# PSUM bank assignment of the MLP blocks over the transpose banks, and the filler matmuls' wait count

A Trainium2 kernel in raw Bass, reviewed for correctness before it was run.

## The reference

~~~python
import numpy as np
import jax
import jax.numpy as jnp
def _softmax(x, axis=-1):
    return jax.nn.softmax(x, axis=axis)
def _gelu(x):
    return jax.nn.gelu(x, approximate=True)
def _silu(x):
    return jax.nn.silu(x)
def _sigmoid(x):
    return jax.nn.sigmoid(x)
def _layernorm(x, axis=-1, eps=1e-05):
    m = jnp.mean(x, axis=axis, keepdims=True)
    v = jnp.var(x, axis=axis, keepdims=True)
    return (x - m) / jnp.sqrt(v + eps)
def _scatter_add(tgt, idx, src, axis=0):
    return tgt.at[idx].add(src)
def _segment_sum(src, seg, n):
    return jax.ops.segment_sum(src, seg, n)
kernel_name = 'mk_dlrm_tower_d1_rec_r8_6b107f'
def setup_inputs(seed: int=0):
    np.random.seed(seed)
    _w = jnp.asarray
    def _rec_inputs():
        import jax
        import jax.numpy as jnp
        _tk = jax.random.key(seed)
        ids = jnp.stack([jax.random.randint(jax.random.fold_in(_tk, 200 + f), (512,), 0, v, jnp.int32) for f, v in enumerate([125000, 12500, 1000, 12500, 1000, 1250, 1000, 12500, 1250, 1250, 12500, 1250, 1250, 1000, 1000, 1250, 1250, 1000, 1000, 12500, 1250, 12500, 12500, 1000, 1000, 1250])], axis=1)
        tbl_0 = 0.05 * jax.random.normal(jax.random.fold_in(_tk, 500 + 0), (125000, 128), jnp.float32)
        tbl_1 = 0.05 * jax.random.normal(jax.random.fold_in(_tk, 500 + 1), (12500, 128), jnp.float32)
        tbl_2 = 0.05 * jax.random.normal(jax.random.fold_in(_tk, 500 + 2), (1000, 128), jnp.float32)
        tbl_3 = 0.05 * jax.random.normal(jax.random.fold_in(_tk, 500 + 3), (12500, 128), jnp.float32)
        tbl_4 = 0.05 * jax.random.normal(jax.random.fold_in(_tk, 500 + 4), (1000, 128), jnp.float32)
        tbl_5 = 0.05 * jax.random.normal(jax.random.fold_in(_tk, 500 + 5), (1250, 128), jnp.float32)
        tbl_6 = 0.05 * jax.random.normal(jax.random.fold_in(_tk, 500 + 6), (1000, 128), jnp.float32)
        tbl_7 = 0.05 * jax.random.normal(jax.random.fold_in(_tk, 500 + 7), (12500, 128), jnp.float32)
        tbl_8 = 0.05 * jax.random.normal(jax.random.fold_in(_tk, 500 + 8), (1250, 128), jnp.float32)
        tbl_9 = 0.05 * jax.random.normal(jax.random.fold_in(_tk, 500 + 9), (1250, 128), jnp.float32)
        tbl_10 = 0.05 * jax.random.normal(jax.random.fold_in(_tk, 500 + 10), (12500, 128), jnp.float32)
        tbl_11 = 0.05 * jax.random.normal(jax.random.fold_in(_tk, 500 + 11), (1250, 128), jnp.float32)
        tbl_12 = 0.05 * jax.random.normal(jax.random.fold_in(_tk, 500 + 12), (1250, 128), jnp.float32)
        tbl_13 = 0.05 * jax.random.normal(jax.random.fold_in(_tk, 500 + 13), (1000, 128), jnp.float32)
        tbl_14 = 0.05 * jax.random.normal(jax.random.fold_in(_tk, 500 + 14), (1000, 128), jnp.float32)
        tbl_15 = 0.05 * jax.random.normal(jax.random.fold_in(_tk, 500 + 15), (1250, 128), jnp.float32)
        tbl_16 = 0.05 * jax.random.normal(jax.random.fold_in(_tk, 500 + 16), (1250, 128), jnp.float32)
        tbl_17 = 0.05 * jax.random.normal(jax.random.fold_in(_tk, 500 + 17), (1000, 128), jnp.float32)
        tbl_18 = 0.05 * jax.random.normal(jax.random.fold_in(_tk, 500 + 18), (1000, 128), jnp.float32)
        tbl_19 = 0.05 * jax.random.normal(jax.random.fold_in(_tk, 500 + 19), (12500, 128), jnp.float32)
        tbl_20 = 0.05 * jax.random.normal(jax.random.fold_in(_tk, 500 + 20), (1250, 128), jnp.float32)
        tbl_21 = 0.05 * jax.random.normal(jax.random.fold_in(_tk, 500 + 21), (12500, 128), jnp.float32)
        tbl_22 = 0.05 * jax.random.normal(jax.random.fold_in(_tk, 500 + 22), (12500, 128), jnp.float32)
        tbl_23 = 0.05 * jax.random.normal(jax.random.fold_in(_tk, 500 + 23), (1000, 128), jnp.float32)
        tbl_24 = 0.05 * jax.random.normal(jax.random.fold_in(_tk, 500 + 24), (1000, 128), jnp.float32)
        tbl_25 = 0.05 * jax.random.normal(jax.random.fold_in(_tk, 500 + 25), (1250, 128), jnp.float32)
        _rk = jax.random.fold_in(_tk, 7)
        r_dense_features = -0.000520686 + 1.00062 * jax.random.normal(jax.random.fold_in(_rk, 101), (512, 128), jnp.float32)
        W_top1 = 0.0405887 * jax.random.normal(jax.random.fold_in(_tk, 801), (607, 512), jnp.float32)
        W_top2 = 0.0441942 * jax.random.normal(jax.random.fold_in(_tk, 802), (512, 256), jnp.float32)
        W_top3 = 0.0625 * jax.random.normal(jax.random.fold_in(_tk, 803), (256, 1), jnp.float32)
        b_top1 = jnp.zeros((512,), jnp.float32)
        b_top2 = jnp.zeros((256,), jnp.float32)
        return (r_dense_features, ids, tbl_0, tbl_1, tbl_2, tbl_3, tbl_4, tbl_5, tbl_6, tbl_7, tbl_8, tbl_9, tbl_10, tbl_11, tbl_12, tbl_13, tbl_14, tbl_15, tbl_16, tbl_17, tbl_18, tbl_19, tbl_20, tbl_21, tbl_22, tbl_23, tbl_24, tbl_25, W_top1, b_top1, W_top2, b_top2, W_top3)
    r_dense_features, ids, tbl_0, tbl_1, tbl_2, tbl_3, tbl_4, tbl_5, tbl_6, tbl_7, tbl_8, tbl_9, tbl_10, tbl_11, tbl_12, tbl_13, tbl_14, tbl_15, tbl_16, tbl_17, tbl_18, tbl_19, tbl_20, tbl_21, tbl_22, tbl_23, tbl_24, tbl_25, W_top1, b_top1, W_top2, b_top2, W_top3 = _rec_inputs()
    def _L0_rec_setup():
        import jax, jax.numpy as jnp
        import numpy as np
        B, F, D = (2048, 26, 128)
        key = jax.random.key(seed)
        k1, k2 = jax.random.split(key)
        dense_features = jax.random.normal(k1, (B, D), dtype=jnp.float32)
        sparse_values = jax.random.normal(k2, (B, F, D), dtype=jnp.float32)
        return {'dense_features': dense_features, 'sparse_values': sparse_values}
    _L0_rec_all = _L0_rec_setup()
    _L0_rec_in = {k: v for k, v in _L0_rec_all.items() if k in ()}
    del _L0_rec_all
    return {'r_dense_features': r_dense_features, 'ids': ids, 'tbl_0': tbl_0, 'tbl_1': tbl_1, 'tbl_2': tbl_2, 'tbl_3': tbl_3, 'tbl_4': tbl_4, 'tbl_5': tbl_5, 'tbl_6': tbl_6, 'tbl_7': tbl_7, 'tbl_8': tbl_8, 'tbl_9': tbl_9, 'tbl_10': tbl_10, 'tbl_11': tbl_11, 'tbl_12': tbl_12, 'tbl_13': tbl_13, 'tbl_14': tbl_14, 'tbl_15': tbl_15, 'tbl_16': tbl_16, 'tbl_17': tbl_17, 'tbl_18': tbl_18, 'tbl_19': tbl_19, 'tbl_20': tbl_20, 'tbl_21': tbl_21, 'tbl_22': tbl_22, 'tbl_23': tbl_23, 'tbl_24': tbl_24, 'tbl_25': tbl_25, 'W_top1': W_top1, 'b_top1': b_top1, 'W_top2': W_top2, 'b_top2': b_top2, 'W_top3': W_top3}
def reference(r_dense_features, ids, tbl_0, tbl_1, tbl_2, tbl_3, tbl_4, tbl_5, tbl_6, tbl_7, tbl_8, tbl_9, tbl_10, tbl_11, tbl_12, tbl_13, tbl_14, tbl_15, tbl_16, tbl_17, tbl_18, tbl_19, tbl_20, tbl_21, tbl_22, tbl_23, tbl_24, tbl_25, W_top1, b_top1, W_top2, b_top2, W_top3):
    import jax
    import jax.numpy as jnp
    def _L0_rec_ref(dense_features, sparse_values):
        import jax, jax.numpy as jnp
        import numpy as np
        B, F, D = (2048, 26, 128)
        sd = jnp.einsum('bfd,bd->bf', sparse_values, dense_features)
        ss = jnp.einsum('bfd,bgd->bfg', sparse_values, sparse_values)
        iu, ju = jnp.triu_indices(F, k=1)
        pairs = ss[:, iu, ju]
        return jnp.concatenate([dense_features, sd, pairs], axis=1)
    e = jnp.stack([tbl_0[ids[:, 0]], tbl_1[ids[:, 1]], tbl_2[ids[:, 2]], tbl_3[ids[:, 3]], tbl_4[ids[:, 4]], tbl_5[ids[:, 5]], tbl_6[ids[:, 6]], tbl_7[ids[:, 7]], tbl_8[ids[:, 8]], tbl_9[ids[:, 9]], tbl_10[ids[:, 10]], tbl_11[ids[:, 11]], tbl_12[ids[:, 12]], tbl_13[ids[:, 13]], tbl_14[ids[:, 14]], tbl_15[ids[:, 15]], tbl_16[ids[:, 16]], tbl_17[ids[:, 17]], tbl_18[ids[:, 18]], tbl_19[ids[:, 19]], tbl_20[ids[:, 20]], tbl_21[ids[:, 21]], tbl_22[ids[:, 22]], tbl_23[ids[:, 23]], tbl_24[ids[:, 24]], tbl_25[ids[:, 25]]], axis=1)
    z = _L0_rec_ref(r_dense_features, e)
    z = z.reshape(z.shape[0], -1)
    h = jnp.concatenate([z, r_dense_features], axis=1)
    h = jnp.maximum(h @ W_top1 + b_top1, 0.0)
    h = jnp.maximum(h @ W_top2 + b_top2, 0.0)
    y = h @ W_top3
    return y
_drawn_inputs = setup_inputs
def setup_inputs(seed=0):
    import zlib
    import numpy as np
    out = dict(_drawn_inputs(seed))
    spreads = {'b_top1': (0.0, 0.1), 'b_top2': (0.0, 0.1)}
    factors = {}
    for name, (base, spread) in spreads.items():
        noise = np.random.default_rng([zlib.crc32(name.encode()), seed]).standard_normal(out[name].shape)
        drawn = base * np.exp(spread * noise) if base else spread * noise
        out[name] = jnp.asarray(drawn.astype(out[name].dtype))
    for name, factor in factors.items():
        out[name] = (out[name] * factor).astype(out[name].dtype)
    return out
~~~

## The kernel before

This version failed with a data race:

~~~text
PsumBankConflict: PSUM bank conflict (core 0): PE WRITE(turn_ps1) and the earlier Activation READ(turn_ps1) both use PSUM bank 1, partitions 0-31, and nothing orders them: the earlier instruction is Activation instruction #65 and engine PE is only synchronized with Activation instructions through #63. Two engines may not access one 2048-byte PSUM bank within the same 32-partition quadrant at the same time, reads included and whether or not their bytes overlap (here partitions 0-127 on Activation and 0-127 on PE): the bank is one single-ported RAM per partition and the hardware does not arbitrate. On trn2 the NEFF runs to completion and NRT reports TRAINIUM_NC_ERROR_TYPE_PSUM_COLLISION (NRT_EXEC_COMPLETED_WITH_ERR, code 1004), a colliding read can return corrupted data and a colliding Activation or DVE write is mostly dropped; measured for every pairing of a PE write, an Activation read or write and a DVE read or write in one block, clean across quadrants and across banks. Order the two with a semaphore wait, or put them on different banks. (neuron-cc's scheduler fences such pairs, in a pass concourse does not run; Tile serializes the accesses to each PSUM bank.)
Prior Instruction I-425 : ACT Activation wait:S[turned]>=11 out=[dt.float32@vecs_set+10776:[[14336, 128], [28, 128], [1, 3]]] in=[dt.float32@turn_ps1_set:[[512, 128], [1, 128], [128, 3]], 0, 1, 0] func=ActivationFunctionType.Copy  update:S[vecs_moved]++1
[cut]
~~~

~~~python
from contextlib import ExitStack
import numpy as np
import concourse.bass as bass
from concourse import mybir
F32 = mybir.dt.float32
F32R = mybir.dt.float32r
I32 = mybir.dt.int32
I16 = mybir.dt.int16
ALU = mybir.AluOpType
ACT = mybir.ActivationFunctionType
P = 128
BATCH, DIM, FIELDS = 512, 128, 26
TILES = BATCH // P
SLOTS = FIELDS + 1
HALF = (SLOTS - 1) // 2
ETS = SLOTS + 1
H1, H2 = 512, 256
ONEHOT = [2, 4, 6, 13, 14, 17, 18, 23, 24, 5, 8, 9, 11]
CHUNKS = [8, 8, 8, 8, 8, 8, 8, 8, 8, 10, 10, 10, 10]
NOH = len(ONEHOT)
CH_MAX = max(CHUNKS)
ROW_COLS = CH_MAX
GATHERED = [f for f in range(FIELDS) if f not in ONEHOT]
GROUP = [2, 4, 4, 3]
GROUPS = len(GROUP)
GROUP_AT = [sum(GROUP[:i]) for i in range(GROUPS + 1)]
DENSE_SLOT = 1
SET_SLOT = [0, 2, 4, 6, 8, 10, 12]
GROUP_SLOT = [14, 16, 20, 24]
BY_DVE = [(2, 1), (2, 2), (2, 3), (3, 0), (3, 1)]
BY_PE = [(t, i) for t in range(TILES) for i in range(GROUPS) if (t, i) not in BY_DVE]
PE_GROUPS = [sum(u <= t for u, _ in BY_PE) for t in range(TILES)]
DVE_GROUPS = [sum(u <= t for u, _ in BY_DVE) for t in range(TILES)]
assert GROUP_AT[-1] == len(GATHERED) and SLOTS % 2 == 1
RAWS = 3
SETS = [[0], [1, 2], [3, 4], [5, 6], [7, 8], [9, 10], [11, 12]]
SET_COUNT = len(SETS)
def unit_columns(u):
    n = [CHUNKS[j] for j in SETS[u // 2]]
    half, rest = min(n) // 2, (min(n) + max(n)) // 2
    cs = [*range(half), *range(min(n), rest)] if u % 2 == 0 else [*range(half, min(n)), *range(rest, max(n))]
    return [(c, s) for c in cs for s in range(len(n)) if c < n[s]]
UNITS = 2 * SET_COUNT
COLS = [unit_columns(u) for u in range(UNITS)]
COLS_MAX = max(len(q) for q in COLS)
MARKS = [[(c, [x for x, _ in q].index(c), [s for x, s in q if x == c][0], [x for x, _ in q].count(c))
          for c in sorted({x for x, _ in q})] for q in COLS]
TURN_BANKS = 3
PAUSES = (41, 43)
PARTS = 8
ACT_MARKS = [0, 0, 1, 1, 1, 1, 0, 1, 1, 1, 1, 1, 1, 1]
ACT_AT = [3, 3, 3, 3, 3, 3, 3, 3, 3, 3, 4, 4, 4, 4]
def by_act(u, m):
    return ACT_AT[u] <= m < ACT_AT[u] + ACT_MARKS[u]
DVE_MARKS = [len(MARKS[u]) - ACT_MARKS[u] for u in range(UNITS)]
NEAR = SLOTS - HALF
ZCH = 3
ZF = SLOTS // ZCH
ZK = ZF * HALF
AHEAD = ZF + HALF
BLK = 32
QUADS = P // BLK
NT1, NT2 = H1 // P, H2 // P
FROM = [0, 2 * P, 3 * P]
SIZE = [2 * P, P, P]
PLACE = [0, 0, P]
BLOCKS = len(SIZE)
def slot_fields():
    at = {DENSE_SLOT: 0}
    for slot, fields in zip(SET_SLOT, SETS):
        at.update({slot + s: 1 + ONEHOT[j] for s, j in enumerate(fields)})
    at.update({GROUP_SLOT[i] + k: 1 + GATHERED[GROUP_AT[i] + k] for i in range(GROUPS) for k in range(GROUP[i])})
    return [at[slot] for slot in range(SLOTS)]
def w1_pair_rows():
    of = slot_fields()
    rows = []
    for f in range(SLOTS):
        for step in range(1, HALF + 1):
            a, b = sorted((of[f], of[(f + step) % SLOTS]))
            if a == 0:
                rows.append(DIM + b - 1)
            else:
                i, j = a - 1, b - 1
                rows.append(DIM + FIELDS + i * FIELDS - i * (i + 1) // 2 + j - i - 1)
    return rows
def dlrm_tower(nc, ids, ids_oh, dense_t, oh_tables, tables, w1_pairs, w1_dense, w2, w3, b1, b2, ident, rows, out):
    ctx = ExitStack()
    with ctx:
        def sb(name, shape, dt=F32):
            return ctx.enter_context(nc.sbuf_tensor(name, shape, dt))
        def psum(name, shape):
            return ctx.enter_context(nc.psum_tensor(name, shape, F32))
        def sem(name):
            return ctx.enter_context(nc.semaphore(name))
        ids_sb = sb("ids_sb", [P, TILES * FIELDS], I32)
        ids_bc = sb("ids_bc", [P, NOH, BATCH], I16)
        ident_sb = sb("ident_sb", [P, P])
        rows_sb = sb("rows_sb", [P, 2 * ROW_COLS + 1])
        raw = sb("raw", [P, RAWS, COLS_MAX * DIM])
        hi = sb("hi", [P, 2, COLS_MAX * DIM], F32R)
        lo = sb("lo", [P, 2, COLS_MAX * DIM], F32R)
        onehot = sb("onehot", [P, 2, COLS_MAX * BATCH], F32R)
        dist = sb("dist", [P, 2 * BATCH])
        vecs = sb("vecs", [P, BATCH, ETS])
        dense = sb("dense", [P, BATCH])
        got = sb("got", [P, TILES, len(GATHERED), DIM])
        zfull = sb("zfull", [P, SLOTS + HALF, BLK])
        pairs = sb("pairs", [P, SLOTS, HALF])
        zt = sb("zt", [ZK, ZCH, 2 * P])
        w1p_sb = sb("w1p_sb", [ZK, ZCH, H1])
        w1d_sb = sb("w1d_sb", [P, 2, H1])
        w2_sb = sb("w2_sb", [P, NT1, H2])
        w3_sb = sb("w3_sb", [P, NT2])
        b1_sb = sb("b1_sb", [P, NT1])
        b2_sb = sb("b2_sb", [P, NT2])
        h1 = sb("h1", [P, NT1, 2 * P])
        h2 = dist[:].rearrange("p (m b) -> p m b", m=NT2)
        y_sb = sb("y_sb", [P, TILES])
        turn_ps = [psum(f"turn_ps{i}", [P, 512]) for i in range(TURN_BANKS)]
        gram_banks = psum("gram_ps", [P, 2, 512])
        gram_ps = gram_banks[:].rearrange("p s (b g) -> p (s b) g", g=BLK)
        zt_ps = psum("zt_ps", [P, 512])
        h1_banks = psum("h1_ps", [P, 2, 512])
        h1_ps = [h1_banks[:, i, :] for i in range(2)]
        set_banks = [h1_banks, gram_banks]
        banks_of = [h1_ps, h1_ps, turn_ps[1:3]]
        h1_at = [[banks_of[g][n // 2][:, n % 2 * SIZE[g]:(n % 2 + 1) * SIZE[g]] for n in range(NT1)] for g in range(BLOCKS)]
        h2_at = [[banks_of[g][m][:, 0:SIZE[g]] for m in range(NT2)] for g in range(BLOCKS)]
        y_ps = zt_ps[:, ZCH * P:ZCH * P + TILES]
        zt0_ps = turn_ps[0][0:ZK, 0:P]
        blank = sem("blank")
        ids_in = sem("ids_in")
        rows_in = sem("rows_in")
        bc_in = [sem(f"bc_in{k}") for k in range(SET_COUNT)]
        table_in = [sem(f"table_in{u}") for u in range(UNITS)]
        table0_in = sem("table0_in")
        ident_in = sem("ident_in")
        dense_in = sem("dense_in")
        weights_in = sem("weights_in")
        dense_moved = sem("dense_moved")
        gathered = [[sem(f"gathered{t}_{i}") for i in range(GROUPS)] for t in range(TILES)]
        hi_ready = sem("hi_ready")
        lo_ready = sem("lo_ready")
        oh_dve = sem("oh_dve")
        dist_ready = sem("dist_ready")
        oh_act = sem("oh_act")
        looked_up = sem("looked_up")
        fixed_ready = sem("fixed_ready")
        turned = sem("turned")
        vecs_moved = sem("vecs_moved")
        dve_turned = sem("dve_turned")
        gram_done = sem("gram_done")
        z_ready = sem("z_ready")
        near_ready = sem("near_ready")
        pairs_ready = sem("pairs_ready")
        zt_done = sem("zt_done")
        zt_ready = sem("zt_ready")
        zt0_ready = sem("zt0_ready")
        w1_summed = sem("w1_summed")
        h1_done = sem("h1_done")
        h1a_ready = sem("h1a_ready")
        h1b_ready = sem("h1b_ready")
        h2_done = sem("h2_done")
        h2_ready = sem("h2_ready")
        h2_far_ready = sem("h2_far_ready")
        y_done = sem("y_done")
        y_ready = sem("y_ready")
        out_done = sem("out_done")
        def walk(f0, f1):
            z = zfull[:]
            return bass.AP(z.tensor, z.offset + BLK + (BLK + 1) * f0, [z.ap[0], [BLK + 1, f1 - f0], [BLK, HALF]])
        def width(u):
            return len(COLS[u]) * DIM
        def dve_marks(u, m):
            return sum(DVE_MARKS[:u]) + sum(not by_act(u, i) for i in range(m))
        def act_marks(u, m):
            return sum(ACT_MARKS[:u]) + sum(by_act(u, i) for i in range(m))
        def mark_of(u, q):
            return [c for c, _, _, _ in MARKS[u]].index(COLS[u][q][0])
        def columns(u, m):
            c, q, s, n = MARKS[u][m]
            j = SETS[u // 2][s]
            there = onehot[:, u % 2, q * BATCH:(q + n) * BATCH].rearrange("p (n b) -> p n b", n=n)
            return there, ids_bc[:, j:j + n, :]
        block = ctx.enter_context(nc.Block())
        @block.sync
        def _(sp):
            sp.dma_start(ids_bc[:, 0:len(SETS[0]), :], ids_oh[0:len(SETS[0])].rearrange("(o j) b -> o j b", o=1).to_broadcast(
                [P, len(SETS[0]), BATCH])).then_inc(bc_in[0], 16)
            sp.dma_start(ids_sb[:], ids).then_inc(ids_in, 16)
            for u in range(1, UNITS):
                if u >= RAWS:
                    sp.wait_ge(lo_ready, u - RAWS + 1)
                sp.dma_start(raw[:, u % RAWS, 0:width(u)], oh_tables[u]).then_inc(table_in[u], 16)
                if u == 1:
                    sp.dma_start(ident_sb[:], ident).then_inc(ident_in, 16)
                if u % 2 == 1 and u < UNITS - 1:
                    k = u // 2 + 1
                    j, n = SETS[k][0], len(SETS[k])
                    sp.dma_start(ids_bc[:, j:j + n, :], ids_oh[j:j + n].rearrange("(o j) b -> o j b", o=1).to_broadcast(
                        [P, n, BATCH])).then_inc(bc_in[k], 16)
            sp.dma_start(dense[:], dense_t).then_inc(dense_in, 16)
            for there, here in ((w1p_sb, w1_pairs), (w1d_sb, w1_dense), (w2_sb, w2), (w3_sb, w3), (b1_sb, b1), (b2_sb, b2)):
                sp.dma_start(there[:], here).then_inc(weights_in, 16)
            sp.wait_ge(y_ready, 1)
            sp.dma_start(out, y_sb[:]).then_inc(out_done, 16)
            sp.wait_ge(out_done, 16)
        @block.gpsimd
        def _(pool):
            pool.wait_ge(ids_in, 16)
            for t in range(TILES):
                for i, k in ((i, k) for i in range(GROUPS) for k in range(GROUP_AT[i], GROUP_AT[i + 1])):
                    at = t * FIELDS + GATHERED[k]
                    if t * len(GATHERED) + k in PAUSES:
                        pool.wait_ge(gram_done, PAUSES.index(t * len(GATHERED) + k) + 1)
                    nc.gpsimd.indirect_dma_start(
                        out=got[:, t, k, :], out_offset=None, in_=tables[k],
                        in_offset=bass.IndirectOffsetOnAxis(ap=ids_sb[:, at:at + 1], axis=0),
                    ).then_inc(gathered[t][i], 16)
        @block.scalar
        def _(act):
            half = width(0) // 2
            act.dma_start(rows_sb[:], rows).then_inc(rows_in, 16)
            act.dma_start(raw[:, 0, 0:half], oh_tables[0][:, 0:half]).then_inc(table0_in, 16)
            act.dma_start(raw[:, 0, half:width(0)], oh_tables[0][:, half:]).then_inc(table_in[0], 16)
            def split(u):
                if u >= 2:
                    act.wait_ge(looked_up, u - 1)
                if u == 0:
                    act.wait_ge(table0_in, 16)
                    nc.scalar.activation(hi[:, 0, 0:half], raw[:, 0, 0:half], ACT.Copy).then_inc(hi_ready, 1)
                    act.wait_ge(table_in[0], 16)
                    nc.scalar.activation(hi[:, 0, half:width(0)], raw[:, 0, half:width(0)], ACT.Copy).then_inc(hi_ready, 1)
                else:
                    act.wait_ge(table_in[u], 16)
                    nc.scalar.activation(hi[:, u % 2, 0:width(u)], raw[:, u % RAWS, 0:width(u)], ACT.Copy).then_inc(hi_ready, 1)
            def mark(u):
                act.wait_ge(rows_in, 16)
                act.wait_ge(bc_in[u // 2], 16)
                for m in range(ACT_AT[u], ACT_AT[u] + ACT_MARKS[u]):
                    c, _, _, fields = MARKS[u][m]
                    there, row_numbers = columns(u, m)
                    far = dist[:, 0:fields * BATCH].rearrange("p (n b) -> p n b", n=fields)
                    n = act_marks(u, m)
                    if n > 0:
                        act.wait_ge(oh_act, n)
                    nc.scalar.activation(far, row_numbers, ACT.Square, bias=rows_sb[:, ROW_COLS + c:ROW_COLS + c + 1]
                                         ).then_inc(dist_ready, 1)
                    act.wait_ge(dist_ready, n + 1)
                    nc.scalar.activation(there, far, ACT.Relu, bias=rows_sb[:, 2 * ROW_COLS:], scale=-1.0
                                         ).then_inc(oh_act, 1)
            def move_looked_up(k, b0=0, b1=BATCH):
                act.wait_ge(looked_up, 2 * k + 2)
                at, n = SET_SLOT[k], len(SETS[k])
                nc.scalar.activation(vecs[:, b0:b1, at:at + n], set_banks[k % 2][:, 0:n, b0:b1].rearrange("d s b -> d b s"),
                                     ACT.Copy).then_inc(fixed_ready, 1)
            def move_group(t, i):
                n = BY_PE.index((t, i))
                act.wait_ge(turned, n + 1)
                nc.scalar.activation(
                    vecs[:, t * P:(t + 1) * P, GROUP_SLOT[i]:GROUP_SLOT[i] + GROUP[i]],
                    turn_ps[n % TURN_BANKS][:, 0:GROUP[i] * P].rearrange("d (s b) -> d b s", s=GROUP[i]),
                    ACT.Copy).then_inc(vecs_moved, 1)
            def relu_h1a(g):
                act.wait_ge(h1_done, 2 * g + 1)
                for n in range(NT1 // 2):
                    nc.scalar.activation(h1[:, n, PLACE[g]:PLACE[g] + SIZE[g]], h1_at[g][n], ACT.Relu, bias=b1_sb[:, n:n + 1]
                                         ).then_inc(h1a_ready, 1)
            def relu_h2(g):
                act.wait_ge(h2_done, NT2 * g + 1)
                nc.scalar.activation(h2[:, 0, FROM[g]:FROM[g] + SIZE[g]], h2_at[g][0], ACT.Relu, bias=b2_sb[:, 0:1]
                                     ).then_inc(h2_ready, 1)
            def near_pairs(t):
                act.wait_ge(z_ready, 2 * t + 1)
                if t > 0:
                    act.wait_ge(zt_done, t)
                nc.scalar.activation(pairs[:, 0:NEAR, :], walk(0, NEAR), ACT.Copy).then_inc(near_ready, 1)
            split(0)
            mark(0)
            split(1)
            mark(1)
            split(2)
            mark(2)
            move_looked_up(0)
            split(3)
            mark(3)
            move_group(0, 0)
            split(4)
            mark(4)
            move_looked_up(1)
            move_group(0, 1)
            split(5)
            mark(5)
            split(6)
            mark(6)
            move_looked_up(2)
            move_group(0, 2)
            split(7)
            mark(7)
            move_group(0, 3)
            split(8)
            mark(8)
            move_looked_up(3)
            move_group(1, 0)
            split(9)
            mark(9)
            move_group(1, 1)
            split(10)
            mark(10)
            move_looked_up(4)
            move_group(1, 2)
            split(11)
            mark(11)
            split(12)
            mark(12)
            move_looked_up(5)
            move_group(1, 3)
            split(13)
            mark(13)
            move_looked_up(6, 0, P)
            move_looked_up(6, P, BATCH)
            act.wait_ge(weights_in, 6 * 16)
            move_group(2, 0)
            near_pairs(0)
            near_pairs(1)
            relu_h1a(0)
            relu_h2(0)
            near_pairs(2)
            move_group(3, 2)
            move_group(3, 3)
            relu_h1a(1)
            act.wait_ge(z_ready, 2 * (TILES - 1) + 1)
            act.wait_ge(zt_done, TILES - 1)
            nc.scalar.activation(pairs[:, 0:ZF, :], walk(0, ZF), ACT.Copy).then_inc(near_ready, 1)
            act.wait_ge(z_ready, 2 * (TILES - 1) + 2)
            nc.scalar.activation(pairs[:, ZF:NEAR, :], walk(ZF, NEAR), ACT.Copy).then_inc(near_ready, 1)
            act.wait_ge(zt_done, TILES)
            nc.scalar.activation(zt[:, 0, P:], zt0_ps, ACT.Copy).then_inc(zt0_ready, 1)
            relu_h2(1)
            relu_h1a(2)
            relu_h2(2)
            act.wait_ge(y_done, 1)
            nc.scalar.activation(y_sb[:], y_ps, ACT.Copy).then_inc(y_ready, 1)
        @block.vector
        def _(dve):
            nc.vector.memset(h1[:, 0, :], 0.0).then_inc(blank, 1)
            dve.wait_ge(rows_in, 16)
            for u in range(UNITS):
                if u % 2 == 0:
                    dve.wait_ge(bc_in[u // 2], 16)
                if u >= 2:
                    dve.wait_ge(looked_up, u - 1)
                for m, (c, _, _, _) in enumerate(MARKS[u]):
                    if by_act(u, m):
                        continue
                    there, row_numbers = columns(u, m)
                    nc.vector.tensor_scalar(there, row_numbers, rows_sb[:, c:c + 1], None, ALU.is_equal).then_inc(oh_dve, 1)
                dve.wait_ge(hi_ready, u + 2)
                nc.vector.tensor_tensor(lo[:, u % 2, 0:width(u)], raw[:, u % RAWS, 0:width(u)],
                                        hi[:, u % 2, 0:width(u)], ALU.subtract).then_inc(lo_ready, 1)
            dve.wait_ge(dense_in, 16)
            nc.vector.tensor_copy(vecs[:, :, DENSE_SLOT], dense[:]).then_inc(dense_moved, 1)
            dve.wait_ge(weights_in, 6 * 16)
            nc.vector.tensor_tensor(w1d_sb[:, 0, :], w1d_sb[:, 0, :], w1d_sb[:, 1, :], ALU.add).then_inc(w1_summed, 1)
            def turn_group(t, i):
                dve.wait_ge(gathered[t][i], 16 * GROUP[i])
                for r in range(QUADS):
                    for c in range(QUADS):
                        last = nc.vector.transpose(
                            vecs[BLK * c:BLK * (c + 1), t * P + BLK * r:t * P + BLK * (r + 1),
                                 GROUP_SLOT[i]:GROUP_SLOT[i] + GROUP[i]].rearrange("d b s -> d s b"),
                            got[BLK * r:BLK * (r + 1), t, GROUP_AT[i]:GROUP_AT[i + 1], BLK * c:BLK * (c + 1)])
                last.then_inc(dve_turned, 1)
            def pair_products(t):
                dve.wait_ge(gram_done, t + 1)
                if t > 0:
                    dve.wait_ge(near_ready, t)
                    dve.wait_ge(pairs_ready, t)
                nc.vector.transpose(zfull[:, 0:SLOTS, :], gram_ps[:, :, 0:SLOTS].rearrange("q b g -> q g b")
                                    ).then_inc(z_ready, 1)
                nc.vector.transpose(zfull[:, SLOTS:, :], gram_ps[:, :, 0:HALF].rearrange("q b g -> q g b")
                                    ).then_inc(z_ready, 1)
                dve.wait_ge(z_ready, 2 * t + 2)
                if t > 0:
                    dve.wait_ge(zt_done, t)
                nc.vector.tensor_copy(pairs[:, NEAR:, :], walk(NEAR, SLOTS)).then_inc(pairs_ready, 1)
            def zt_copy(t):
                dve.wait_ge(zt_done, t + 1)
                if t == 2:
                    dve.wait_ge(h1_done, 2)
                at = t % 2 * P
                nc.vector.tensor_copy(zt[:, :, at:at + P], zt_ps[0:ZK, 0:ZCH * P].rearrange("k (c b) -> k c b", c=ZCH)
                                      ).then_inc(zt_ready, 1)
            def relu_h1b(g):
                dve.wait_ge(h1_done, 2 * g + 2)
                for n in range(NT1 // 2, NT1):
                    nc.vector.tensor_scalar(h1[:, n, PLACE[g]:PLACE[g] + SIZE[g]], h1_at[g][n], b1_sb[:, n:n + 1], 0.0,
                                            ALU.add, ALU.max).then_inc(h1b_ready, 1)
            def relu_h2_far(g):
                dve.wait_ge(h2_done, NT2 * g + 2)
                nc.vector.tensor_scalar(h2[:, 1, FROM[g]:FROM[g] + SIZE[g]], h2_at[g][1], b2_sb[:, 1:2], 0.0, ALU.add, ALU.max
                                        ).then_inc(h2_far_ready, 1)
            turn_group(2, 1)
            turn_group(2, 2)
            pair_products(0)
            zt_copy(0)
            turn_group(2, 3)
            pair_products(1)
            zt_copy(1)
            turn_group(3, 0)
            relu_h1b(0)
            relu_h2_far(0)
            turn_group(3, 1)
            pair_products(2)
            zt_copy(2)
            relu_h1b(1)
            dve.wait_ge(gram_done, TILES)
            dve.wait_ge(near_ready, TILES - 1)
            dve.wait_ge(pairs_ready, TILES - 1)
            for row, g0, g1 in ((0, 0, AHEAD), (AHEAD, AHEAD, SLOTS), (SLOTS, 0, HALF)):
                nc.vector.transpose(zfull[:, row:row + g1 - g0, :], gram_ps[:, :, g0:g1].rearrange("q b g -> q g b")
                                    ).then_inc(z_ready, 1)
            dve.wait_ge(z_ready, 2 * (TILES - 1) + 3)
            dve.wait_ge(zt_done, TILES - 1)
            nc.vector.tensor_copy(pairs[:, NEAR:, :], walk(NEAR, SLOTS)).then_inc(pairs_ready, 1)
            dve.wait_ge(zt_done, TILES + 1)
            nc.vector.tensor_copy(zt[:, 1:, P:], zt_ps[0:ZK, P:ZCH * P].rearrange("k (c b) -> k c b", c=ZCH - 1)
                                  ).then_inc(zt_ready, 1)
            relu_h2_far(1)
            relu_h1b(2)
            relu_h2_far(2)
        @block.tensor
        def _(pe):
            def look_up(u):
                banks = set_banks[u // 2 % 2]
                if u >= 4 and u % 2 == 0:
                    pe.wait_ge(fixed_ready, u // 2 - 1)
                for q, (c, s) in enumerate(COLS[u]):
                    m = mark_of(u, q)
                    if by_act(u, m):
                        pe.wait_ge(oh_act, act_marks(u, m) + 1)
                    else:
                        pe.wait_ge(oh_dve, dve_marks(u, m) + 1)
                    if q == 0:
                        pe.wait_ge(hi_ready, u + 2 if u > 0 else 1)
                    if u == 0 and q == len(COLS[0]) // 2:
                        pe.wait_ge(hi_ready, 2)
                    nc.tensor.matmul(banks[:, s, :], hi[:, u % 2, q * DIM:(q + 1) * DIM],
                                     onehot[:, u % 2, q * BATCH:(q + 1) * BATCH], start=(c == 0), stop=False)
                pe.wait_ge(lo_ready, u + 1)
                for q, (c, s) in enumerate(COLS[u]):
                    last = nc.tensor.matmul(banks[:, s, :], lo[:, u % 2, q * DIM:(q + 1) * DIM],
                                            onehot[:, u % 2, q * BATCH:(q + 1) * BATCH], start=False,
                                            stop=(c == CHUNKS[SETS[u // 2][s]] - 1))
                last.then_inc(looked_up, 1)
            def keep_busy(bank, moved):
                pe.wait_ge(vecs_moved, moved)
                nc.tensor.matmul(turn_ps[bank][:, 0:H2], ident_sb[:], w2_sb[:, 0, :], start=True, stop=True)
            def turn_group(t, i):
                n = BY_PE.index((t, i))
                pe.wait_ge(gathered[t][i], 16 * GROUP[i])
                if n >= TURN_BANKS:
                    pe.wait_ge(vecs_moved, n + 1 - TURN_BANKS)
                for k in range(GROUP[i]):
                    last = nc.tensor.transpose(turn_ps[n % TURN_BANKS][:, k * P:(k + 1) * P], got[:, t, GROUP_AT[i] + k, :],
                                               ident_sb[:])
                last.then_inc(turned, 1)
            def gram(t, part=0, parts=1):
                if part == 0:
                    pe.wait_ge(vecs_moved, PE_GROUPS[t])
                    if DVE_GROUPS[t] > 0:
                        pe.wait_ge(dve_turned, DVE_GROUPS[t])
                    if t > 0:
                        pe.wait_ge(z_ready, 2 * t)
                for b in range(BLK * part // parts, BLK * (part + 1) // parts):
                    for j in range(QUADS):
                        v = vecs[:, t * P + BLK * j + b, 0:SLOTS]
                        last = nc.tensor.matmul(gram_ps[BLK * j:BLK * j + SLOTS, b, 0:SLOTS], v, v,
                                                start=True, stop=True)
                if part == parts - 1:
                    last.then_inc(gram_done, 1)
            def turn_pairs(t, c0=0):
                pe.wait_ge(near_ready, t + 1 if c0 == 0 else t + 2)
                for c in range(c0, ZCH):
                    if ZF * (c + 1) > NEAR >= ZF * c:
                        pe.wait_ge(pairs_ready, t + 1)
                    last = nc.tensor.transpose(zt_ps[0:ZK, c * P:(c + 1) * P],
                                               pairs[:, ZF * c:ZF * (c + 1), :].rearrange("b f s -> b (f s)"),
                                               ident_sb[:])
                last.then_inc(zt_done, 1)
            def layer1_dense(g, parts=range(NT1)):
                for n in parts:
                    nc.tensor.matmul(h1_at[g][n], w1d_sb[:, 0, n * P:(n + 1) * P], dense[:, FROM[g]:FROM[g] + SIZE[g]],
                                     start=(n % 2 == 0), stop=False, skip_group_check=True)
            def layer1_pairs_of_tile(t, parts=range(NT1)):
                pe.wait_ge(zt_ready, t + 1)
                for n in parts:
                    for c in range(ZCH):
                        last = nc.tensor.matmul(h1_at[0][n][:, t * P:(t + 1) * P], w1p_sb[:, c, n * P:(n + 1) * P],
                                                zt[:, c, t * P:(t + 1) * P],
                                                start=False, stop=(c == ZCH - 1), skip_group_check=True)
                    if t == 1 and n % 2 == 1:
                        last.then_inc(h1_done, 1)
            def layer1_pairs(g, c0=0, parts=range(NT1)):
                pe.wait_ge(zt_ready, g + 2)
                for n in parts:
                    for c in range(c0, ZCH):
                        last = nc.tensor.matmul(h1_at[g][n], w1p_sb[:, c, n * P:(n + 1) * P],
                                                zt[:, c, PLACE[g]:PLACE[g] + SIZE[g]],
                                                start=False, stop=(c == ZCH - 1), skip_group_check=True)
                    if n % 2 == 1:
                        last.then_inc(h1_done, 1)
            def layer2(g):
                for m in range(NT2):
                    for n in range(NT1):
                        if m == 0 and n == 0:
                            pe.wait_ge(h1a_ready, NT1 // 2 * (g + 1))
                        if m == 0 and n >= NT1 // 2:
                            pe.wait_ge(h1b_ready, NT1 // 2 * g + n - NT1 // 2 + 1)
                        last = nc.tensor.matmul(h2_at[g][m], w2_sb[:, n, m * P:(m + 1) * P],
                                                h1[:, n, PLACE[g]:PLACE[g] + SIZE[g]],
                                                start=(n == 0), stop=(n == NT1 - 1))
                    last.then_inc(h2_done, 1)
            def layer3(t):
                for m in range(NT2):
                    pe.wait_ge(h2_far_ready if m else h2_ready, max(1, t))
                    last = nc.tensor.matmul(y_ps[:, t:t + 1], h2[:, m, t * P:(t + 1) * P], w3_sb[:, m:m + 1],
                                            start=(m == 0), stop=(m == NT2 - 1))
                if t == TILES - 1:
                    last.then_inc(y_done, 1)
            pe.wait_ge(blank, 1)
            for _ in range(5):
                nc.tensor.matmul(turn_ps[2][:, 0:2 * P], h1[:, 0, 0:P], h1[:, 0, :], start=True, stop=True)
            look_up(0)
            look_up(1)
            look_up(2)
            pe.wait_ge(ident_in, 16)
            turn_group(0, 0)
            look_up(3)
            turn_group(0, 1)
            look_up(4)
            look_up(5)
            turn_group(0, 2)
            look_up(6)
            turn_group(0, 3)
            look_up(7)
            turn_group(1, 0)
            look_up(8)
            turn_group(1, 1)
            look_up(9)
            turn_group(1, 2)
            look_up(10)
            look_up(11)
            turn_group(1, 3)
            look_up(12)
            look_up(13)
            turn_group(2, 0)
            pe.wait_ge(fixed_ready, SET_COUNT)
            pe.wait_ge(dense_moved, 1)
            gram(0, 0, PARTS)
            gram(0, 1, PARTS)
            pe.wait_ge(weights_in, 6 * 16)
            pe.wait_ge(w1_summed, 1)
            pe.wait_ge(fixed_ready, SET_COUNT + 1)
            layer1_dense(0, [0])
            gram(0, 2, PARTS)
            gram(0, 3, PARTS)
            layer1_dense(0, [1])
            gram(0, 4, PARTS)
            gram(0, 5, PARTS)
            layer1_dense(0, [2])
            gram(0, 6, PARTS)
            gram(0, 7, PARTS)
            layer1_dense(0, [3])
            keep_busy(2, len(BY_PE[:PE_GROUPS[2]]))
            keep_busy(2, len(BY_PE[:PE_GROUPS[2]]))
            gram(1, 0, PARTS)
            gram(1, 1, PARTS)
            turn_pairs(0)
            gram(1, 2, PARTS)
            gram(1, 3, PARTS)
            gram(1, 4, PARTS)
            layer1_pairs_of_tile(0, [0])
            gram(1, 5, PARTS)
            gram(1, 6, PARTS)
            gram(1, 7, PARTS)
            layer1_pairs_of_tile(0, [1])
            layer1_pairs_of_tile(0, [2])
            turn_pairs(1)
            layer1_pairs_of_tile(0, [3])
            layer1_pairs_of_tile(1)
            layer2(0)
            gram(2, 0, PARTS)
            gram(2, 1, PARTS)
            pe.wait_ge(h2_ready, 1)
            pe.wait_ge(h2_far_ready, 1)
            layer1_dense(1, [0])
            gram(2, 2, PARTS)
            layer1_dense(1, [1])
            gram(2, 3, PARTS)
            layer3(0)
            gram(2, 4, PARTS)
            layer1_dense(1, [2])
            gram(2, 5, PARTS)
            layer3(1)
            gram(2, 6, PARTS)
            layer1_dense(1, [3])
            gram(2, 7, PARTS)
            turn_group(3, 2)
            turn_group(3, 3)
            turn_pairs(2)
            layer1_dense(2, [0])
            layer1_pairs(1, parts=[0])
            gram(3, 0, PARTS)
            gram(3, 1, PARTS)
            layer1_dense(2, [1])
            layer1_pairs(1, parts=[1])
            gram(3, 2, PARTS)
            gram(3, 3, PARTS)
            layer1_dense(2, [2])
            layer1_pairs(1, parts=[2])
            gram(3, 4, PARTS)
            gram(3, 5, PARTS)
            layer1_dense(2, [3])
            layer1_pairs(1, parts=[3])
            gram(3, 6, PARTS)
            gram(3, 7, PARTS)
            layer2(1)
            pe.wait_ge(near_ready, TILES)
            nc.tensor.transpose(zt0_ps, pairs[:, 0:ZF, :].rearrange("b f s -> b (f s)"), ident_sb[:]).then_inc(zt_done, 1)
            turn_pairs(TILES - 1, 1)
            pe.wait_ge(zt0_ready, 1)
            for n in range(NT1):
                nc.tensor.matmul(h1_at[2][n], w1p_sb[:, 0, n * P:(n + 1) * P], zt[:, 0, P:],
                                 start=False, stop=False, skip_group_check=True)
            layer1_pairs(2, c0=1)
            layer3(2)
            layer2(2)
            layer3(TILES - 1)
def kernel(**inputs):
    import concourse.bacc as bacc
    from concourse.bass_utils import run_bass_kernel_spmd
    a = {k: np.asarray(v) for k, v in inputs.items()}
    ids = a["ids"]
    w1 = a["W_top1"]
    row_of = (np.arange(P)[:, None] + P * np.arange(CH_MAX)[None, :]).astype(np.float32)
    rows = np.concatenate([row_of, -row_of, np.ones((P, 1), np.float32)], axis=1)
    arrays = {
        "ids": ids.reshape(P, TILES * FIELDS),
        "ids_oh": np.concatenate([ids[:, f].reshape(P, TILES).T.reshape(BATCH) for f in ONEHOT]).reshape(NOH, BATCH).astype(np.int16),
        "dense_t": a["r_dense_features"].reshape(P, TILES, DIM).transpose(2, 1, 0).reshape(DIM, BATCH),
        "w1_pairs": w1[w1_pair_rows()].reshape(ZCH, ZK, H1).transpose(1, 0, 2),
        "w1_dense": np.stack([w1[:DIM], w1[-DIM:]], axis=1),
        "w2": a["W_top2"].reshape(NT1, P, H2).transpose(1, 0, 2),
        "w3": a["W_top3"].reshape(NT2, P).T,
        "b1": a["b_top1"].reshape(NT1, P).T,
        "b2": a["b_top2"].reshape(NT2, P).T,
        "ident": np.eye(P, dtype=np.float32),
        "rows": rows,
    }
    padded = [np.concatenate([a[f"tbl_{f}"], np.zeros((n * P - len(a[f"tbl_{f}"]), DIM), np.float32)])
              for f, n in zip(ONEHOT, CHUNKS)]
    for u in range(UNITS):
        arrays[f"oh_{u}"] = np.concatenate([padded[SETS[u // 2][s]][c * P:(c + 1) * P] for c, s in COLS[u]], axis=1)
    for f in GATHERED:
        arrays[f"tbl_{f}"] = a[f"tbl_{f}"]
    arrays = {k: np.ascontiguousarray(v) for k, v in arrays.items()}
    nc = bacc.Bacc("TRN2", target_bir_lowering=False, num_devices=1)
    d = {k: nc.dram_tensor(k, v.shape, mybir.dt.from_np(v.dtype), kind="ExternalInput").ap()
         for k, v in arrays.items()}
    y = nc.dram_tensor("y", (BATCH, 1), F32, kind="ExternalOutput").ap()
    dlrm_tower(nc, d["ids"], d["ids_oh"], d["dense_t"], [d[f"oh_{u}"] for u in range(UNITS)],
               [d[f"tbl_{f}"] for f in GATHERED], d["w1_pairs"], d["w1_dense"], d["w2"], d["w3"],
               d["b1"], d["b2"], d["ident"], d["rows"], y.rearrange("(p t) o -> p (t o)", t=TILES))
    r = run_bass_kernel_spmd(nc, [arrays], core_ids=[0])
    return r.results[0]["y"]
~~~

## The change

The last MLP block (batch columns 384 to 511) keeps its layer-1 and layer-2 partial sums in two of the three transpose banks. The change takes those two banks in the opposite order, so that the first dense matmuls of the block go to the bank that has been idle longest, and the bank of the last PE-transposed group is taken only after `gram(3, 0)`. The count handed to `keep_busy` is written as `PE_GROUPS[2]` in place of the length of a slice.

~~~diff
--- before.py
+++ after.py
@@ -122,9 +122,9 @@
         zt_ps = psum("zt_ps", [P, 512])
         h1_banks = psum("h1_ps", [P, 2, 512])
         h1_ps = [h1_banks[:, i, :] for i in range(2)]
         set_banks = [h1_banks, gram_banks]
-        banks_of = [h1_ps, h1_ps, turn_ps[1:3]]
+        banks_of = [h1_ps, h1_ps, [turn_ps[2], turn_ps[1]]]
         h1_at = [[banks_of[g][n // 2][:, n % 2 * SIZE[g]:(n % 2 + 1) * SIZE[g]] for n in range(NT1)] for g in range(BLOCKS)]
         h2_at = [[banks_of[g][m][:, 0:SIZE[g]] for m in range(NT2)] for g in range(BLOCKS)]
         y_ps = zt_ps[:, ZCH * P:ZCH * P + TILES]
         zt0_ps = turn_ps[0][0:ZK, 0:P]
@@ -571,10 +571,10 @@
             layer1_dense(0, [2])
             gram(0, 6, PARTS)
             gram(0, 7, PARTS)
             layer1_dense(0, [3])
-            keep_busy(2, len(BY_PE[:PE_GROUPS[2]]))
-            keep_busy(2, len(BY_PE[:PE_GROUPS[2]]))
+            keep_busy(2, PE_GROUPS[2])
+            keep_busy(2, PE_GROUPS[2])
             gram(1, 0, PARTS)
             gram(1, 1, PARTS)
             turn_pairs(0)
             gram(1, 2, PARTS)
~~~

## The check

The check is the build for the chip, then a run in the instruction-level simulator with its race detector on. The run must end, and the outputs must be finite and agree with the reference within bounds. The ways it can end:

A. it passes
B. a data race: two accesses to the same memory (SBUF, PSUM or DRAM) that nothing orders, a PSUM bank conflict among them
C. a semaphore race: a wait that different increments can meet, or an increment or clear that is not ordered with a wait and can change what the wait sees
D. deadlock or hang: instructions wait on each other for ever, whether the build finds the cycle, the simulator stops, or the run times out
E. NaN or inf turns up in an output or on the way
F. wrong values: finite, but they differ from the reference by more than the check allows
G. a read of memory that was never written or still holds another tile's data, or an access out of bounds
H. the build refuses the kernel: no space, an operand or instruction that the hardware rules do not allow, or a check of the builder such as low-precision accumulation
I. the chip stops the program with an error

## The review, before the run

**The reported conflict.** `BY_PE` holds 11 groups: n=0..7 for tiles 0 and 1, n=8 for (2,0), n=9 for (3,2), n=10 for (3,3). `n % TURN_BANKS` puts n=8 in `turn_ps[2]`, n=9 in `turn_ps[0]` and n=10 in `turn_ps[1]`. Before, `layer1_dense(2, [0])` wrote `turn_ps[1]` right after `turn_pairs(2)`, with PE ordered only behind `near_ready` 3.

Now `h1_at[2][0:2]` lie in `turn_ps[2]`. Its last ACT reader is n=8, which raises `vecs_moved` to 9. PE has waited for 9 in `keep_busy(2, PE_GROUPS[2])` and again in `gram(2, 0)`.

`layer1_dense(2, [2])` is the first write of the block to `turn_ps[1]`. It follows `gram(3, 0)`, whose `pe.wait_ge(vecs_moved, PE_GROUPS[t])` waits for 11, so n=10 has been read. Closed.

**`keep_busy`.** `len(BY_PE[:9])` and `PE_GROUPS[2]` are both 9. ACT reaches `move_group(2, 0)` without needing gram 1, so there is no cycle.

**Accumulation bits in the swapped banks.** `start=(n % 2 == 0)` clears `turn_ps[2]` at n=0 and `turn_ps[1]` at n=2. The odd n then overwrites clear columns. No transpose, filler or `zt0_ps` (bank 0) write falls into these banks afterwards, so the sums survive until `layer1_pairs(2, c0=1)`.

**Later use of the two banks.** ACT's `relu_h1a(2)` reads `turn_ps[2]` after `h1_done` 5, while PE writes n=2,3 in `turn_ps[1]`. DVE's `relu_h1b(2)` reads `turn_ps[1]` after 6. `layer2(2)` writes `h2_at[2][0]` in `turn_ps[2]` after `h1a_ready` 6. It writes `h2_at[2][1]` in `turn_ps[1]` after `h1b_ready` 6. ACT then reads bank 2 at `h2_done` 5 while PE is in bank 1. No pair overlaps.

**Other banks after the old stopping point.**
- `h1_banks`, block 1: `layer2(1)` waits `h1a_ready` 4 before bank 0, and `h1b_ready` 4 before bank 1.
- `gram_ps`: `gram(3)` waits `z_ready` 6; DVE reads after `gram_done` 4 and PE never writes it again.
- `zt_ps` with `y_ps`: layer3(0) and layer3(1) run after `zt_ready` 2. `turn_pairs(3, 1)` runs after `zt_ready` 3, and layer3(2) after `zt_ready` 4. The y columns 384..387 lie outside the transposes.
- `turn_ps[0]`: the `zt0_ps` transpose follows `vecs_moved` 11.

**Tile 3 tail, SBUF.** `walk(0, 9)` reaches row 21, below `AHEAD` = 22, so `z_ready` 7 suffices. `walk(9, 14)` reaches row 26, covered by 8. DVE's far walk reaches row 39 and waits for 9. Writes to `pairs` follow `zt_done` 3. ACT writes `zt[:, 0, P:]` and DVE `zt[:, 1:, P:]`, which are disjoint; the former tile-1 data has been consumed by `h1_done` 2.

**Reuse of `h1`.** Blocks 1 and 2 overwrite columns of block 0. ACT and DVE write only after `h1_done` 3 to 6, which PE raises after `layer2(0)` in its own order.

**Counts and hangs.** `zt_done` reaches 5 (0, 1, 2, zt0, final), `near_ready` 5, `pairs_ready` 4, `zt_ready` 4, `h1_done` 6 and `h2_done` 6. Every wait lies within its total. ACT passes `relu_h1a(1)` at `h1_done` 3, before it needs `z_ready` 7 from gram 3, and PE's `near_ready` 4 depends on nothing later. No cycle was found. Each compute semaphore here has one incrementing engine, and shared DMA semaphores are awaited at their full totals.

**Values.** Sample order p*4+t agrees in ids, dense and output. `w1_pair_rows` matches `zfull[f+1+s, f]`. The hi/lo split keeps the lookup close to fp32. Gram partitions 27..31 of each quadrant were written by earlier lookups, so the full-height transposes read no unwritten PSUM.

**Least trust.** The tail from `turn_pairs(2)` to `layer3(TILES - 1)`: the earlier run stopped at its beginning, so its races and final values rest on reading alone.

A 0.87, B 0.05, C 0.01, D 0.02, E 0.005, F 0.03, G 0.005, H 0.005, I 0.005.

Forecast: A

## The result

The version passed the check. It also gave the right result on a Trainium2 chip.

## Why

**The reported conflict.** The earlier run decides what was wrong. PE wrote `turn_ps1`, and nothing ordered that write behind an earlier Activation read of it that waits on `S[turned]>=11`.

That read is `move_group(3, 3)`, the eleventh entry of `BY_PE` (n=10), and 10 % 3 = 1. The old list put `h1_at[2][0]` in `turn_ps[1]`, and `layer1_dense(2, [0])` comes directly after `turn_pairs(2)`. The newest ACT work PE knew of there was `near_ready` 3. ACT raises that in `near_pairs(2)`, two activations before the read. This fits the message's #63 against #65.

**The swap.** Of the two edits only `[turn_ps[2], turn_ps[1]]` alters the program, since `len(BY_PE[:9])` and `PE_GROUPS[2]` are both 9. Now `layer1_dense(2, [0])` writes `turn_ps[2]`. Its last reader is `move_group(2, 0)`, n=8, which raises `vecs_moved` to 9. PE has already waited for 9 in `keep_busy(2, PE_GROUPS[2])`.

The first block-2 write to `turn_ps[1]` is `layer1_dense(2, [2])`. It follows `gram(3, 0)`, whose `pe.wait_ge(vecs_moved, PE_GROUPS[t])` asks for 11. So no new wait was needed. Placing `layer1_dense(2, [2])` ahead of `gram(3, 0)` would restore the same unordered pair (not run).

**Writers and readers move together.** Both `h1_at` and `h2_at` index `banks_of`, so PE, `relu_h1a`, `relu_h1b`, `relu_h2` and `relu_h2_far` all follow the swap. Had only `h1_at` been swapped, `h2_at[2][0]` would have stayed in `turn_ps[1]`. `layer2(2)` starts its first matmul after `h1a_ready` 6 alone, and waits on `h1b_ready` only from n=2. DVE's `relu_h1b(2)` could then still be reading that bank (not run).

As written, `h2_at[2][0]` shares `turn_ps[2]` with the n=0 and n=1 sums, which ACT has read by `h1a_ready` 6. `h2_at[2][1]` shares `turn_ps[1]` and is written after `h1b_ready` 6.

**Partial sums.** By the PSUM page of the Trainium skill, a starting matmul clears the written bits of the whole bank in the quadrants it writes. `start=(n % 2 == 0)` therefore fires once per bank, at n=0 and n=2, and the odd n overwrites clear columns. The block's sums stay open across `layer1_pairs(1)`, `gram(3)`, `layer2(1)` and the last pair transposes. None of these writes `turn_ps[1]` or `turn_ps[2]`, and `zt0_ps` lies in `turn_ps[0]`. A filler matmul into `turn_ps[2]` inside that span would have cleared the bits and lost a sum (not run).

**The tail after the old stop.** `turn_ps[0]` is reused for `zt0_ps` after `vecs_moved` 11. `zt_ps` takes the last transposes after `zt_ready` 3, and `layer3(2)` writes its y column there after `zt_ready` 4. Tile 3's early walk reads rows up to 21, below `AHEAD` = 22, so `z_ready` 7 is enough.

**What is not settled.** The passing run shows that these orderings hold together. Of them, the earlier run shows a need for the one that puts PE behind `move_group(3, 3)`; the others were not left out in any run shown, so their need is not tested. The effect of the swap on running time is not shown.

## On a chip

A simulator pass leaves open how the chip rounds the `F32R` copies and matmuls behind the hi/lo lookup; no statement shown covers that rounding, and only the chip's right result speaks for it. It also leaves real timing open: the PSUM page of the Trainium skill says a collision near the edge of the overlap can return wrong data with no error, so the semaphore order in the code has to carry the argument.

## The review in hindsight

The forecast was right. The deciding step was to number the PE groups, map each to its bank by `n % TURN_BANKS`, and find the wait that covers each bank's last reader: "It follows `gram(3, 0)`, whose `pe.wait_ge(vecs_moved, PE_GROUPS[t])` waits for 11, so n=10 has been read."

It then followed the swapped banks through their second use, where `layer2(2)` writes over the layer-1 sums, and did not stop at the reported pair. It also read the tail that the earlier run had not passed, and named it as the place of least trust.

One step was thin: "The hi/lo split keeps the lookup close to fp32" was stated without working out a rounding error. The earlier run had stopped before any output could be compared, so that claim had no support until this run.

## What to carry to other kernels

When a PSUM bank is lent to a later phase, number the earlier users, find the last access by each other engine in each bank, and name the wait on the new writer's engine that covers it. If one bank is free earlier than another, giving it to the first writer can remove a conflict without a new wait. After such a swap, follow every alias of the bank, including a second result written over the first and the matmul whose start flag clears the written bits of the whole bank in the quadrants it writes.
